# Two-layer max-aggregating graph network with residual and normalised node output

A Trainium2 kernel in raw Bass, and a series of changes to it. Each change is traced through the code, then its result is given.

The kernel walks 98 groups of up to 512 edges or nodes in three phases; each_group unrolls the first SLOTS groups, runs two Fori loops split at SPLIT, and unrolls the last two groups. The first phase gathers x rows by src, multiplies them into messages and takes a running maximum per destination with tensor_tensor_scan over bars; the rows go to the DRAM tensor maxima. Beside that it counts destinations into a histogram, and its later groups start a lookup of src_last by one-hot matmuls (hot_rows, pick_rows, pick_columns), which the second phase finishes while it computes layer 2. The last phase gathers maxima by node_last, adds the root terms, applies the leaky slope, adds x and normalises. Every engine has its own stream, and explicit semaphores with counted thresholds order all reuse of the slot and pair buffers.

## The inputs

The reference program's inputs, by name, type and shape:

~~~text
x: float32 [50000, 96]
src: int32 [50000]
dst: int32 [50000]
edge_attr_32: float32 [50000, 32]
L0_gnn_W1_msg: float32 [96, 96]
L0_gnn_W1_edge: float32 [32, 96]
L0_gnn_W1_root: float32 [96, 96]
L0_gnn_b1: float32 [96]
L0_gnn_W2_msg: float32 [96, 96]
L0_gnn_W2_edge: float32 [32, 96]
L0_gnn_W2_root: float32 [96, 96]
L0_gnn_b2: float32 [96]
~~~

## The kernel

This version passes the check below. Parts that the changes do not touch are left out, as marked.

~~~python
from contextlib import ExitStack
import concourse.bass as bass
from concourse import mybir
NODES = 50000
EDGES = 50000
D = 96
DE = 32
P = 128
U = 4
GROUP = P * U
GROUPS = -(-NODES // GROUP)
LAST_PARTS = (NODES - (GROUPS - 1) * GROUP) // U
SLOTS = 4
LOOPS = GROUPS // SLOTS
COLS = GROUPS * U
HP = 125
HT = EDGES // HP
HSTEPS = 8
HFIRST = 2
SPLIT = (HFIRST + HT // HSTEPS) // SLOTS
LOOKED1 = GROUPS - 1 - SPLIT * SLOTS + 1
ROWS2 = 2
COLS2 = COLS // ROWS2
SLOPE = 0.01
EPS = 1e-5
BARRED = -3.3895e38
assert EDGES == NODES and HP * HT == EDGES and LAST_PARTS * U + (GROUPS - 1) * GROUP == NODES
assert SPLIT * SLOTS == HFIRST + HT // HSTEPS and LOOKED1 + SPLIT * SLOTS == GROUPS
class Group:
    def __init__(self, i, j, late=False):
        self.i, self.j, self.late = i, j, late
        self.index = i * SLOTS + j
        self.static = isinstance(i, int)
        self.slot = j % SLOTS
        self.pair = j % 2
        self.parts = LAST_PARTS if self.static and self.index == GROUPS - 1 else P
        self.width = self.parts * U
        self.start = self.index * GROUP
        self.round = i + j // SLOTS
        self.pair_round = i * 2 + j // 2
    def back(self, n):
        if self.static and self.index < n:
            return None
        return Group(self.i, self.j - n, self.late)
    def on(self, n):
        if self.static and self.index + n >= GROUPS:
            return None
        return Group(self.i, self.j + n, self.late)
def each_group(eng, body, between=None):
    for j in range(SLOTS):
        body(Group(0, j))
    with eng.Fori(1, SPLIT) as i:
        for j in range(SLOTS):
            body(Group(i, j))
    if between:
        between()
    with eng.Fori(SPLIT, LOOPS) as i:
        for j in range(SLOTS):
            body(Group(i, j, True))
    for j in range(LOOPS * SLOTS, GROUPS):
        body(Group(0, j, True))
def build_gnn(nc, x, src, dst, attr, w1_msg, w1_edge, w1_root, b1, w2_msg, w2_edge, w2_root, b2, out):
    f32, bf16 = mybir.dt.float32, mybir.dt.bfloat16
    i32, i16 = mybir.dt.int32, mybir.dt.int16
    ALU, ACT, AX = mybir.AluOpType, mybir.ActivationFunctionType, mybir.AxisListType
    barred = nc.dram_tensor("barred", (EDGES,), bf16, kind="Internal").ap()
    src_rows = nc.dram_tensor("src_rows", (GROUPS * GROUP,), bf16, kind="Internal").ap()
    maxima = nc.dram_tensor("maxima", (EDGES + P, 2 * D), f32, kind="Internal").ap()
    src_side = nc.dram_tensor("src_side", (GROUPS, P, GROUP), f32, kind="Internal").ap()
    maxima_halves = maxima.rearrange("e (h d) -> (e h) d", h=2)
    def group_rows(array, g):
        return array[bass.ds(g.start, g.width), :].rearrange("(p u) d -> p u d", u=U)
    def side_of(g, first, last):
        return src_side[bass.ds(g.index, 1), first:last, 0:g.width].rearrange("o p c -> (o p) c")
    with ExitStack() as ctx:
        def make(stack):
            def sb(name, shape, dt=f32):
                return stack.enter_context(nc.sbuf_tensor(name, shape, dt))
            def ps(name, shape, dt=f32):
                return stack.enter_context(nc.psum_tensor(name, shape, dt))
            def sem(name):
                return stack.enter_context(nc.semaphore(name))
            return sb, ps, sem
        sb, ps, sem = make(ctx)
        ident = sb("ident", [P, P])
        w1 = sb("w1", [P, D])
        w2 = sb("w2", [P, D])
        root1 = sb("root1", [D, D])
        root2 = sb("root2", [D + 1, D])
        bias1 = sb("bias1", [D, 1])
        node_last = sb("node_last", [P, COLS], i32)
        with ExitStack() as edges:
            sb, ps, sem = make(edges)
            bars = sb("bars", [D, EDGES], bf16)
            src_last = sb("src_last", [P, COLS + U])
            src_col = sb("src_col", [P, COLS])
            iota = sb("iota", [P, COLS], i16)
            row_of = sb("row_of", [P, ROWS2])
            high = sb("high", [P, GROUPS, U], bf16)
            low = sb("low", [P, GROUPS, U], bf16)
            src_row = [sb(f"src_row{n}", [P, GROUP], bf16) for n in range(2)]
            src_hot = sb("src_hot", [P, ROWS2, GROUP], bf16)
            unused = sb("unused", [P, U, COLS2])
            picked = ps("picked", [P, U, 256])
            src_row_loaded = [sem(f"src_row_loaded{n}") for n in range(2)]
            src_hot_ready, picked_ready, looked_up = sem("src_hot_ready"), sem("picked_ready"), sem("looked_up")
            def load_src_row(sp, m):
                if not m.static or m.index >= 2:
                    sp.wait_ge(src_hot_ready, m.index - 1)
                sp.dma_start(src_row[m.pair][:, :], src_rows[bass.ds(m.start, GROUP)].partition_broadcast(P))\
                    .then_inc(src_row_loaded[m.pair], 16)
            def hot_rows(dve, m):
                dve.wait_ge(src_row_loaded[m.pair], (m.pair_round + 1) * 16)
                if not m.static or m.index >= 1:
                    dve.wait_ge(picked_ready, m.index)
                for k in range(ROWS2):
                    last = nc.vector.tensor_scalar(src_hot[:, k, :], src_row[m.pair][:, :], row_of[:, k:k + 1],
                                                   None, ALU.is_equal)
                last.then_inc(src_hot_ready, 1)
            def pick_rows(pe, m):
                pe.wait_ge(src_hot_ready, m.index + 1)
                if not m.static or m.index >= 1:
                    pe.wait_ge(looked_up, m.index)
                for u in range(U):
                    for k in range(ROWS2):
                        for part in (high, low):
                            last = nc.tensor.matmul(picked[:, u, 0:COLS2], src_hot[:, k, u:GROUP:U],
                                                    part[:, k:GROUPS:ROWS2, :], start=(k == 0 and part is high),
                                                    stop=(k == ROWS2 - 1 and part is low))
                last.then_inc(picked_ready, 1)
            def pick_columns(dve, m):
                dve.wait_ge(picked_ready, m.index + 1)
                for u in range(U):
                    last = nc.vector.scalar_tensor_tensor(
                        out=unused[:, u, :], in0=iota[:, 0:COLS2], scalar=src_col[:, bass.ds(m.index * U + u, 1)],
                        in1=picked[:, u, 0:COLS2], op0=ALU.is_equal, op1=ALU.mult,
                        accum_out=src_last[:, bass.ds(m.index * U + u, 1)])
                last.then_inc(looked_up, 1)
            def running_maximum(g, scan, messages):
                prev = g.back(1)
                first = 0.0 if prev is None else scan[prev.pair][:, GROUP - 1:GROUP]
                return nc.vector.tensor_tensor_scan(scan[g.pair][:, 0:g.width], bars[:, bass.ds(g.start, g.width)],
                                                    messages[:, 0:g.width], first, ALU.add, ALU.max)
            with ExitStack() as phase:
                sb, ps, sem = make(phase)
                WIDE = D + DE
# ... lines 147 to 208 left out
                def _(sp):
                    def load(g):
                        if g.back(SLOTS):
                            sp.wait_ge(gathered[g.slot], g.round * 64)
                        sp.dma_start(index[g.slot][0:g.parts, :],
                                     src[bass.ds(g.start, g.width)].rearrange("(p u) -> p u", u=U))\
                            .then_inc(index_loaded[g.slot], 16)
                        if g.static and g.index == 0:
                            sp.dma_start(dst_i[:, :], dst.rearrange("(p t) -> p t", t=HT)).then_inc(dst_loaded, 16)
# ... lines 218 to 226 left out
                    def load_bars(g):
                        if g.back(SLOTS):
                            sp.wait_ge(scanned, g.index - SLOTS + 1)
                        sp.dma_start(bars[:, bass.ds(g.start, g.width)],
                                     barred[bass.ds(g.start, g.width)].partition_broadcast(D))\
                            .then_inc(bars_loaded[g.slot], 16)
                    def body(g):
                        if not g.static or g.index >= SLOTS:
                            load(g)
                            load_bars(g)
                        elif g.index == 0:
                            for j in range(SLOTS):
                                load(Group(0, j))
                            sp.wait_ge(bar_stored, 16)
                            for j in range(SLOTS):
                                load_bars(Group(0, j))
                            whole = (GROUPS - 1) * GROUP
                            sp.dma_start(src_all[:, 0:COLS - U].rearrange("p (g u) -> p g u", u=U),
                                         src[0:whole].rearrange("(g p u) -> p g u", p=P, u=U))\
                                .then_inc(src_all_loaded, 16)
                            sp.wait_ge(const_ready, 7)
                            sp.dma_start(src_all[0:LAST_PARTS, COLS - U:COLS],
                                         src[whole:EDGES].rearrange("(p u) -> p u", u=U))\
                                .then_inc(src_all_loaded, 16)
                            sp.wait_ge(made, 1)
                            sp.dma_start(maxima[EDGES:EDGES + P, :], zero[:, :]).then_inc(zero_stored, 16)
                            sp.wait_ge(code_stored, 32)
                        if g.late and not (g.static and g.index == GROUPS - 1):
                            load_src_row(sp, Group(g.i, g.j - SPLIT * SLOTS + 1))
                    each_group(sp, body, between=lambda: load_src_row(sp, Group(0, 0)))
# ... lines 257 to 261 left out
                def _(pool):
                    p = nc.gpsimd
                    p.memset(ident[:, :], 0.0).then_inc(const_ready, 1)
                    p.iota(iota[:, :], pattern=[[1, COLS]], base=0, channel_multiplier=0,
                           allow_small_or_imprecise_dtypes=True).then_inc(const_ready, 1)
                    p.iota(iota_rows[:, :, :], pattern=[[1, P], [0, HSTEPS]], base=0, channel_multiplier=0,
                           allow_small_or_imprecise_dtypes=True).then_inc(const_ready, 1)
                    p.iota(none_i[:, :], pattern=[[0, 1]], base=EDGES, channel_multiplier=1).then_inc(const_ready, 1)
                    p.memset(before[:, :], 1.0).then_inc(const_ready, 1)
                    p.memset(src_all[:, COLS - U:COLS], 0).then_inc(const_ready, 1)
                    p.memset(src_last[:, COLS:COLS + U], 0.0).then_inc(const_ready, 1)
                    pool.wait_ge(const_ready, 7)
                    p.affine_select(out=ident[:, :], in_=ident[:, :], compare_op=ALU.not_equal, fill=1.0,
                                    base=0, pattern=[[-1, P]], channel_multiplier=1).then_inc(ident_ready, 1)
                    def body(g):
                        pool.wait_ge(index_loaded[g.slot], (g.round + 1) * 16)
                        if g.back(SLOTS):
                            pool.wait_ge(transposed, g.index - SLOTS + 1)
                        pool.sem_inc(pool_step, 1)
                        for u in range(U):
                            p.indirect_dma_start(
                                item[g.slot][0:g.parts, u, 0:D], None, x[:, :],
                                bass.IndirectOffsetOnAxis(ap=index[g.slot][0:g.parts, u:u + 1], axis=0),
                            ).then_inc(gathered[g.slot], 16)
                        if g.static and g.index == 0:
                            p.memset(zero[:, :], 0.0).then_inc(made, 1)
                            for n in range(2):
                                p.memset(rows[n][:, :, D:2 * D], 0.0).then_inc(halves_cleared, 1)
                            p.memset(ones[:, :], 1.0).then_inc(ident_ready, 1)
                            p.affine_select(out=before[:, :], in_=before[:, :], compare_op=ALU.is_gt, fill=0.0,
                                            base=0, pattern=[[1, P]], channel_multiplier=-1).then_inc(ident_ready, 1)
                    each_group(pool, body)
                @block.tensor
                def _(pe):
                    def arrive(g):
                        pe.wait_ge(gathered[g.slot], (g.round + 1) * 64)
                        pe.wait_ge(attr_loaded[g.slot], (g.round + 1) * 16)
                        if g.back(2):
                            pe.wait_ge(feat_ready, g.index - 1)
                        for u in range(U):
                            last = nc.tensor.transpose(item_t[g.pair][:, u:g.width:U], item[g.slot][0:g.parts, u, :],
                                                       ident[0:g.parts, 0:g.parts])
                        last.then_inc(transposed, 1)
                    def products(g):
                        pe.wait_ge(feat_ready, g.index + 1)
# ... lines 307 to 314 left out
                    def go_back(g):
# ... lines 316 to 318 left out
                        for u in range(U):
                            last = nc.tensor.transpose(rows_t[0:g.parts, u, :], scan[g.pair][:, u:g.width:U],
                                                       ident[0:D, 0:D])
                        last.then_inc(rows_back, 1)
                    def count(b):
                        first = b.static and b.index == 0
                        for k in range(HSTEPS):
                            pe.wait_ge(hot_ready, b.index * HSTEPS + k + 1)
                            last = nc.tensor.matmul(hist[:, :], rows_hot[b.pair][:, :, k], cols_hot[b.pair][:, k, :],
                                                    start=(first and k == 0), stop=False, skip_group_check=True)
                        last.then_inc(hot_used, 1)
                    def body(g):
                        arrive(g)
                        if not g.late and g.back(HFIRST + 1):
                            count(g.back(HFIRST + 1))
                        if g.late and not (g.static and g.index == GROUPS - 1):
                            pick_rows(pe, Group(g.i, g.j - SPLIT * SLOTS))
                        if g.back(1):
                            go_back(g.back(1))
                        products(g)
# ... lines 339 to 351 left out
                    go_back(Group(0, GROUPS - 1))
                @block.vector
                def _(dve):
                    done = [0]
                    def chain(instruction):
                        done[0] += 1
                        instruction.then_inc(step, 1)
                        dve.wait_ge(step, done[0])
                    v = nc.vector
                    chain(v.memset(dst_prev[0:1, 0:1], -1))
                    v.memset(zeros[:, :], 0.0)
                    dve.wait_ge(dst_loaded, 48)
                    chain(v.tensor_tensor(dst_prev[:, :], dst_i[:, :], dst_prev[:, :], ALU.not_equal))
                    v.tensor_scalar(bar[:, :], dst_prev[:, :], BARRED, None, ALU.mult).then_inc(bar_ready, 1)
                    v.tensor_scalar(code_a[:, :], dst_i[:, :], 2, P - 1, ALU.logical_shift_right, ALU.bitwise_and)
                    v.tensor_scalar(code_b[:, :], dst_i[:, :], 9, 2, ALU.logical_shift_right, ALU.logical_shift_left)
                    chain(v.tensor_scalar(code_c[:, :], dst_i[:, :], U - 1, None, ALU.bitwise_and))
                    chain(v.tensor_copy(row_code[:, :], code_a[:, :]))
                    chain(v.tensor_tensor(col_code[:, :], code_b[:, :], code_c[:, :], ALU.add))
                    dve.wait_ge(src_loaded, 16)
                    chain(v.tensor_scalar(code_a[:, :], src_i[:, :], 2, ROWS2 * P - 1,
                                          ALU.logical_shift_right, ALU.bitwise_and))
                    v.tensor_copy(src_code[:, :], code_a[:, :]).then_inc(code_ready, 1)
                    dve.wait_ge(const_ready, 7)
                    chain(v.tensor_copy(none[:, :], none_i[:, :]))
                    v.tensor_scalar(none1[:, :], none[:, :], 1.0, None, ALU.add)
                    for k in range(ROWS2):
                        v.tensor_scalar(row_of[:, k:k + 1], none[:, :], float(k * P - EDGES), None, ALU.add)
                    def one_hots(b):
                        if b.back(2):
                            dve.wait_ge(hot_used, b.index - 1)
                        codes = row_code[:, bass.ds(b.index * HSTEPS, HSTEPS)]
                        v.tensor_tensor(rows_hot[b.pair][:, :, :], iota_rows[:, :, :],
# ... lines 385 to 389 left out
                    def body(g):
                        dve.wait_ge(transposed, g.index + 1)
                        if g.back(2):
                            dve.wait_ge(roots_ready, g.index - 1)
                            dve.wait_ge(side_stored[g.pair], g.pair_round * 32)
                        v.tensor_copy(feat[g.pair][:, 0:g.width], item_t[g.pair][:, 0:g.width]).then_inc(feat_ready, 1)
                        if not g.late and g.back(HFIRST):
                            one_hots(g.back(HFIRST))
                        if g.late:
                            m = Group(g.i, g.j - SPLIT * SLOTS)
                            if not (g.static and g.index == GROUPS - 1):
                                pick_columns(dve, m)
                                hot_rows(dve, m.on(1))
                        dve.wait_ge(bars_loaded[g.slot], (g.round + 1) * 16)
                        dve.wait_ge(messages_ready, g.index + 1)
                        if g.back(1):
                            dve.wait_ge(scanned, g.index)
                        if g.back(2):
                            dve.wait_ge(rows_back, g.index - 1)
                        running_maximum(g, scan, messages).then_inc(scanned, 1)
                    def finish_counts():
                        dve.wait_ge(hot_used, HT // HSTEPS)
                        chain(v.tensor_copy(counts[:, :, :], hist[:, :].rearrange("p (g u) -> p g u", u=U)))
                        v.tensor_reduce(row_sum[:, :], counts[:, :, :], AX.X, ALU.add).then_inc(row_sums, 1)
                        v.tensor_scalar(filled[:, :, :], counts[:, :, :], 0.0, None, ALU.is_gt)
                        dve.wait_ge(src_all_loaded, 32)
# ... lines 416 to 424 left out
                        add = v.tensor_tensor(base[:, :], base[:, :], two[:, 0:GROUPS], ALU.add)
                        add.then_inc(sums_read, 1)
                        dve.wait_ge(sums_read, 1)
                        chain(v.tensor_tensor(cum[:, :, 0], counts[:, :, 0], base[:, :], ALU.add))
# ... lines 429 to 442 left out
                def _(act):
# ... lines 444 to 454 left out
                    act.dma_start(src_rows[EDGES:GROUPS * GROUP].rearrange("(p t) -> p t", p=16),
                                  src_code[0:16, 0:(GROUPS * GROUP - EDGES) // 16]).then_inc(code_stored, 16)
                    act.wait_ge(weights_loaded, 16 * 8)
                    def sides(g):
                        act.wait_ge(roots_ready, g.index + 1)
                        if g.back(2):
                            act.wait_ge(side_stored[g.pair], g.pair_round * 32)
                        s.activation(side[g.pair][:, 0:g.width], roots[:, 0:g.width], ACT.Identity,
                                     bias=bias1[:, :]).then_inc(side_ready, 1)
# ... lines 464 to 469 left out
                    def store_rows(g):
                        act.wait_ge(rows_ready, g.index + 1)
                        act.dma_start(group_rows(maxima, g), rows[g.pair][0:g.parts, :, :])\
                            .then_inc(rows_stored[g.pair], 16)
# ... lines 474 to 479 left out
                    def body(g):
                        if g.back(1):
                            row_copy(g.back(1))
                            if g.static and g.index == 1:
                                act.wait_ge(halves_cleared, 2)
                            store_rows(g.back(1))
                        sides(g)
                        store_side(g)
# ... lines 488 to 490 left out
            with ExitStack() as phase:
# ... lines 492 to 510 left out
                def _(sp):
                    def body(g):
                        if g.back(SLOTS):
                            sp.wait_ge(messages_ready, g.index - SLOTS + 1)
                        sp.dma_start(feat[g.slot][:, 0:g.width], side_of(g, 0, P))\
                            .then_inc(side_loaded[g.slot], 16)
                        if not g.late:
                            load_src_row(sp, Group(g.i, g.j + LOOKED1))
                    each_group(sp, body)
                    for n in range(2):
                        sp.wait_ge(rows_stored[n], 16 * (GROUPS // 2))
                @block.gpsimd
                def _(pool):
                    def body(g):
                        pool.wait_ge(index_ready, g.index + 1)
                        if g.back(SLOTS):
                            pool.wait_ge(transposed, g.index - SLOTS + 1)
                        pool.sem_inc(pool_step, 1)
                        for u in range(U):
                            nc.gpsimd.indirect_dma_start(
                                item[g.slot][0:g.parts, u, :], None, maxima_halves[:, :],
                                bass.IndirectOffsetOnAxis(ap=index[g.slot][0:g.parts, u:u + 1], axis=0),
                            ).then_inc(gathered[g.slot], 16)
                    each_group(pool, body)
                @block.tensor
                def _(pe):
                    def arrive(g):
                        pe.wait_ge(gathered[g.slot], (g.round + 1) * 64)
                        if g.back(2):
                            pe.wait_ge(summed, g.index - 1)
                        for u in range(U):
                            last = nc.tensor.transpose(item_t[g.pair][:, u:g.width:U], item[g.slot][0:g.parts, u, :],
                                                       ident[0:g.parts, 0:g.parts])
                        last.then_inc(transposed, 1)
                    def products(g):
                        pe.wait_ge(feat_ready, g.index + 1)
                        if g.back(1):
                            pe.wait_ge(scanned, g.index)
                        nc.tensor.matmul(messages[:, 0:g.width], w2[:, :], feat[g.slot][:, 0:g.width],
                                         start=True, stop=True).then_inc(messages_ready, 1)
                    def go_back(g):
                        pe.wait_ge(scanned, g.index + 1)
                        if g.back(1):
                            pe.wait_ge(rows_ready, g.index)
                        for u in range(U):
                            last = nc.tensor.transpose(rows_t[0:g.parts, u, :], scan[g.pair][:, u:g.width:U],
                                                       ident[0:D, 0:D])
                        last.then_inc(rows_back, 1)
                    def body(g):
                        arrive(g)
                        if not g.late:
                            pick_rows(pe, Group(g.i, g.j + LOOKED1 - 1))
                        if g.back(1):
                            go_back(g.back(1))
                        products(g)
                    each_group(pe, body, between=lambda: pick_rows(pe, Group(0, GROUPS - 1)))
                    go_back(Group(0, GROUPS - 1))
                @block.vector
                def _(dve):
                    v = nc.vector
                    def take_index(g):
                        if g.back(SLOTS):
                            dve.wait_ge(gathered[g.slot], g.round * 64)
                        v.tensor_scalar(index[g.slot][0:g.parts, :], src_last[0:g.parts, bass.ds(g.index * U, U)],
                                        2.0, None, ALU.mult).then_inc(index_ready, 1)
                    def body(g):
                        if g.on(3):
                            take_index(g.on(3))
                        dve.wait_ge(transposed, g.index + 1)
                        dve.wait_ge(side_loaded[g.slot], (g.round + 1) * 16)
                        v.tensor_tensor(feat[g.slot][0:D, 0:g.width], item_t[g.pair][:, 0:g.width],
                                        feat[g.slot][0:D, 0:g.width], ALU.add).then_inc(summed, 1)
                        dve.wait_ge(summed, g.index + 1)
                        v.scalar_tensor_tensor(out=feat[g.slot][0:D, 0:g.width], in0=feat[g.slot][0:D, 0:g.width],
                                               scalar=SLOPE, in1=feat[g.slot][0:D, 0:g.width],
                                               op0=ALU.mult, op1=ALU.max).then_inc(feat_ready, 1)
                        if not g.late:
                            pick_columns(dve, Group(g.i, g.j + LOOKED1 - 1))
                            hot_rows(dve, Group(g.i, g.j + LOOKED1))
                        dve.wait_ge(messages_ready, g.index + 1)
                        if g.back(1):
                            dve.wait_ge(scanned, g.index)
                        if g.back(2):
                            dve.wait_ge(rows_back, g.index - 1)
                        running_maximum(g, scan, messages).then_inc(scanned, 1)
                    dve.wait_ge(looked_up, LOOKED1 - 1)
                    for j in range(3):
                        take_index(Group(0, j))
                    each_group(dve, body, between=lambda: pick_columns(dve, Group(0, GROUPS - 1)))
                @block.scalar
                def _(act):
                    s = nc.scalar
                    def body(g):
                        act.wait_ge(rows_back, g.index + 1)
                        if g.back(2):
                            act.wait_ge(rows_stored[g.pair], g.pair_round * 16)
                        s.activation(rows[g.pair][0:g.parts, :, :], rows_t[0:g.parts, :, :], ACT.Copy)\
                            .then_inc(rows_ready, 1)
                        act.wait_ge(rows_ready, g.index + 1)
                        act.dma_start(group_rows(maxima[:, D:2 * D], g), rows[g.pair][0:g.parts, :, :])\
                            .then_inc(rows_stored[g.pair], 16)
                    each_group(act, body)
        with ExitStack() as phase:
# ... lines 614 to 622 left out
            result = [sb(f"result{n}", [P, U, D]) for n in range(2)]
            stats = [sb(f"stats{n}", [P, U, 6]) for n in range(2)]
            mean_var = [sb(f"mean_var{n}", [P, U, 2]) for n in range(2)]
            std = [sb(f"std{n}", [P, U]) for n in range(2)]
            rstd = [sb(f"rstd{n}", [P, U]) for n in range(2)]
            eps = sb("eps", [P, 1])
            x_t = [ps(f"x_t{n}", [D, GROUP]) for n in range(2)]
            pre1 = [ps(f"pre1_{n}", [D, GROUP]) for n in range(2)]
            pre2 = [ps(f"pre2_{n}", [P, U, D]) for n in range(2)]
            index_loaded = [sem(f"index_loaded_n{n}") for n in range(SLOTS)]
            x_loaded = [sem(f"x_loaded_n{n}") for n in range(SLOTS)]
            gathered = [sem(f"gathered_n{n}") for n in range(SLOTS)]
            const_ready, x_transposed, x_ready = sem("const_ready"), sem("x_transposed"), sem("x_ready")
            pre1_ready, c1_ready = sem("pre1_ready"), sem("c1_ready")
            biased_ready, scaled_ready = sem("biased_ready"), sem("scaled_ready")
            pre2_ready, c2_ready = sem("pre2_ready"), sem("c2_ready")
            y_ready, stats_ready, var_ready = sem("y_ready"), sem("stats_ready"), sem("var_ready")
            std_ready, rstd_ready, result_ready = sem("std_ready"), sem("rstd_ready"), sem("result_ready")
            result_stored = [sem(f"result_stored{n}") for n in range(2)]
            pool_step, dve_step = sem("pool_step_n"), sem("dve_step")
            block = phase.enter_context(nc.Block())
            @block.sync
            def _(sp):
                def body(g):
                    if g.back(SLOTS):
                        sp.wait_ge(gathered[g.slot], g.round * 64)
                    sp.dma_start(index[g.slot][0:g.parts, :], node_last[0:g.parts, bass.ds(g.index * U, U)])\
                        .then_inc(index_loaded[g.slot], 16)
                    if g.back(SLOTS):
                        sp.wait_ge(y_ready, g.index - SLOTS + 1)
                    sp.dma_start(xs[g.slot][0:g.parts, :, :], group_rows(x, g)).then_inc(x_loaded[g.slot], 16)
                each_group(sp, body)
                for n in range(2):
                    sp.wait_ge(result_stored[n], 16 * (GROUPS // 2))
            @block.gpsimd
            def _(pool):
                def body(g):
                    pool.wait_ge(index_loaded[g.slot], (g.round + 1) * 16)
                    if g.back(SLOTS):
                        pool.wait_ge(pre2_ready, g.index - SLOTS + 1)
                    pool.sem_inc(pool_step, 1)
                    for u in range(U):
                        nc.gpsimd.indirect_dma_start(
                            item[g.slot][0:g.parts, u, :], None, maxima[:, :],
                            bass.IndirectOffsetOnAxis(ap=index[g.slot][0:g.parts, u:u + 1], axis=0),
                        ).then_inc(gathered[g.slot], 16)
                each_group(pool, body)
            @block.tensor
            def _(pe):
                def x_columns(g):
                    pe.wait_ge(x_loaded[g.slot], (g.round + 1) * 16)
                    if g.back(2):
                        pe.wait_ge(x_ready, g.index - 1)
                    for u in range(U):
                        last = nc.tensor.transpose(x_t[g.pair][:, u:g.width:U], xs[g.slot][0:g.parts, u, :],
                                                   ident[0:g.parts, 0:g.parts])
                    last.then_inc(x_transposed, 1)
                def layer1(g):
                    pe.wait_ge(x_ready, g.index + 1)
                    if g.back(2):
                        pe.wait_ge(biased_ready, g.index - 1)
                    nc.tensor.matmul(pre1[g.pair][:, 0:g.width], root1[:, :], x_cols[g.pair][:, 0:g.width],
                                     start=True, stop=False)
                    pe.wait_ge(gathered[g.slot], (g.round + 1) * 64)
                    for u in range(U):
                        last = nc.tensor.matmul(pre1[g.pair][:, u:g.width:U], item[g.slot][0:g.parts, u, 0:D],
                                                ident[0:g.parts, 0:g.parts], start=False, stop=(u == U - 1))
                    last.then_inc(pre1_ready, 1)
                def layer2(g):
                    pe.wait_ge(c1_ready, g.index + 1)
                    if g.back(2):
                        pe.wait_ge(c2_ready, g.index - 1)
                    nc.tensor.matmul(pre2[g.pair][0:g.parts, :, :], ident[0:g.parts, 0:g.parts],
                                     item[g.slot][0:g.parts, :, D:2 * D], start=True, stop=False)
                    for u in range(U):
                        last = nc.tensor.matmul(pre2[g.pair][0:g.parts, u, :], c1[g.pair][:, u:g.width:U],
                                                root2[:, :], start=False, stop=(u == U - 1))
                    last.then_inc(pre2_ready, 1)
                def body(g):
                    if g.on(1):
                        x_columns(g.on(1))
                    layer1(g)
                    if g.back(1):
                        layer2(g.back(1))
                x_columns(Group(0, 0))
                each_group(pe, body)
                layer2(Group(0, GROUPS - 1))
            @block.vector
            def _(dve):
                v = nc.vector
                def leak1(g):
                    dve.wait_ge(biased_ready, g.index + 1)
                    if g.back(2):
                        dve.wait_ge(pre2_ready, g.index - 1)
                    v.scalar_tensor_tensor(out=c1[g.pair][0:D, 0:g.width], in0=biased[g.pair][:, 0:g.width],
                                           scalar=SLOPE, in1=biased[g.pair][:, 0:g.width],
                                           op0=ALU.mult, op1=ALU.max).then_inc(c1_ready, 1)
                def moments(g):
                    dve.wait_ge(scaled_ready, g.index + 1)
                    v.scalar_tensor_tensor(out=c2[g.pair][0:g.parts, :, :], in0=pre2[g.pair][0:g.parts, :, :],
                                           scalar=1.0, in1=c2[g.pair][0:g.parts, :, :],
                                           op0=ALU.mult, op1=ALU.max).then_inc(c2_ready, 1)
                    dve.wait_ge(c2_ready, g.index + 1)
                    if g.back(2):
                        dve.wait_ge(result_ready, g.index - 1)
                    v.tensor_tensor(y[g.pair][0:g.parts, :, :], c2[g.pair][0:g.parts, :, :],
                                    xs[g.slot][0:g.parts, :, :], ALU.add).then_inc(y_ready, 1)
                    dve.wait_ge(y_ready, g.index + 1)
                    for u in range(U):
                        last = v.bn_stats(stats[g.pair][0:g.parts, u, :], y[g.pair][0:g.parts, u, :])
                    last.then_inc(stats_ready, 1)
                    dve.wait_ge(stats_ready, g.index + 1)
                    dve.sem_inc(dve_step, 1)
                    for u in range(U):
                        last = v.bn_aggr(mean_var[g.pair][0:g.parts, u, :], stats[g.pair][0:g.parts, u, :])
                    last.then_inc(var_ready, 1)
                def normalize(g):
                    dve.wait_ge(std_ready, g.index + 1)
                    v.reciprocal(rstd[g.pair][0:g.parts, :], std[g.pair][0:g.parts, :]).then_inc(rstd_ready, 1)
                    dve.wait_ge(rstd_ready, g.index + 1)
                    if g.back(2):
                        dve.wait_ge(result_stored[g.pair], g.pair_round * 16)
                    for u in range(U):
                        last = v.tensor_scalar(result[g.pair][0:g.parts, u, :], y[g.pair][0:g.parts, u, :],
                                               mean_var[g.pair][0:g.parts, u, 0:1], rstd[g.pair][0:g.parts, u:u + 1],
                                               ALU.subtract, ALU.mult)
                    last.then_inc(result_ready, 1)
                def body(g):
                    leak1(g)
                    if g.back(2):
                        normalize(g.back(2))
                    if g.back(1):
                        moments(g.back(1))
                v.memset(eps[:, :], EPS).then_inc(const_ready, 1)
                for n in range(2):
                    v.memset(c1[n][D:D + 1, :], 1.0).then_inc(const_ready, 1)
                each_group(dve, body)
                normalize(Group(0, GROUPS - 2))
                moments(Group(0, GROUPS - 1))
                normalize(Group(0, GROUPS - 1))
            @block.scalar
            def _(act):
                s = nc.scalar
                def x_copy(g):
                    act.wait_ge(x_transposed, g.index + 1)
                    if g.back(2):
                        act.wait_ge(pre1_ready, g.index - 1)
                    s.activation(x_cols[g.pair][:, 0:g.width], x_t[g.pair][:, 0:g.width], ACT.Copy)\
                        .then_inc(x_ready, 1)
                def bias(g):
                    act.wait_ge(pre1_ready, g.index + 1)
                    if g.back(2):
                        act.wait_ge(c1_ready, g.index - 1)
                    s.activation(biased[g.pair][:, 0:g.width], pre1[g.pair][:, 0:g.width], ACT.Identity,
                                 bias=bias1[:, :]).then_inc(biased_ready, 1)
                def scale(g):
                    act.wait_ge(pre2_ready, g.index + 1)
                    if g.back(2):
                        act.wait_ge(y_ready, g.index - 1)
                    s.activation(c2[g.pair][0:g.parts, :, :], pre2[g.pair][0:g.parts, :, :], ACT.Copy,
                                 scale=SLOPE).then_inc(scaled_ready, 1)
                def root(g):
                    act.wait_ge(var_ready, g.index + 1)
                    if g.back(2):
                        act.wait_ge(rstd_ready, g.index - 1)
                    s.activation(std[g.pair][0:g.parts, :], mean_var[g.pair][0:g.parts, :, 1], ACT.Sqrt,
                                 bias=eps[0:g.parts, :]).then_inc(std_ready, 1)
                def store(g):
                    act.wait_ge(result_ready, g.index + 1)
                    act.dma_start(group_rows(out, g), result[g.pair][0:g.parts, :, :])\
                        .then_inc(result_stored[g.pair], 16)
                def body(g):
                    if g.on(1):
                        x_copy(g.on(1))
                    bias(g)
                    if g.back(2):
                        root(g.back(2))
                    if g.back(1):
                        scale(g.back(1))
                    if g.back(3):
                        store(g.back(3))
                act.wait_ge(const_ready, 3)
                x_copy(Group(0, 0))
                each_group(act, body)
                root(Group(0, GROUPS - 2))
                scale(Group(0, GROUPS - 1))
                root(Group(0, GROUPS - 1))
                for j in range(GROUPS - 3, GROUPS):
                    store(Group(0, j))
_INS = ["x", "src", "dst", "edge_attr_32", "L0_gnn_W1_msg", "L0_gnn_W1_edge", "L0_gnn_W1_root", "L0_gnn_b1",
        "L0_gnn_W2_msg", "L0_gnn_W2_edge", "L0_gnn_W2_root", "L0_gnn_b2"]
def kernel(**inputs):
# ... lines 815 to 820 left out
    for name in _INS:
        a = _np.ascontiguousarray(inputs[name])
        arrays[f"in_{name}"] = a
        args.append(nc.dram_tensor(f"in_{name}", a.shape, _mybir.dt.from_np(a.dtype), kind="ExternalInput").ap())
    args.append(nc.dram_tensor("out_0", (NODES, D), _mybir.dt.float32, kind="ExternalOutput").ap())
# ... lines 826 to 828 left out
~~~

## The check

Each version is built for the chip and then run in the instruction-level simulator with its race detector on. The run must end, and the outputs must be finite and agree with the reference within bounds. A version can fail by a data race (a PSUM bank conflict among them), a semaphore race, a deadlock, NaN or inf, wrong values, a read of memory that it has not written, or a refusal by the build. The simulator fills memory that was never written with NaN and refuses most reads of bytes that still belong to an earlier tile.

## Change 1, to the kernel above

~~~diff
--- before.py
+++ after.py
@@ -10,13 +10,13 @@
 GROUP = P * U
 GROUPS = -(-NODES // GROUP)
 LAST_PARTS = (NODES - (GROUPS - 1) * GROUP) // U
-SLOTS = 4
+SLOTS = 8
 LOOPS = GROUPS // SLOTS
 COLS = GROUPS * U
 HP = 125
 HT = EDGES // HP
 HSTEPS = 8
-HFIRST = 2
+HFIRST = 6
 SPLIT = (HFIRST + HT // HSTEPS) // SLOTS
 LOOKED1 = GROUPS - 1 - SPLIT * SLOTS + 1
 ROWS2 = 2
@@ -37,7 +37,7 @@
         self.width = self.parts * U
         self.start = self.index * GROUP
         self.round = i + j // SLOTS
-        self.pair_round = i * 2 + j // 2
+        self.pair_round = i * (SLOTS // 2) + j // 2
     def back(self, n):
         if self.static and self.index < n:
             return None
@@ -98,27 +98,26 @@
             row_of = sb("row_of", [P, ROWS2])
             high = sb("high", [P, GROUPS, U], bf16)
             low = sb("low", [P, GROUPS, U], bf16)
-            src_row = [sb(f"src_row{n}", [P, GROUP], bf16) for n in range(2)]
+            src_row = [sb(f"src_row{n}", [P, GROUP], bf16) for n in range(SLOTS)]
             src_hot = sb("src_hot", [P, ROWS2, GROUP], bf16)
             unused = sb("unused", [P, U, COLS2])
             picked = ps("picked", [P, U, 256])
-            src_row_loaded = [sem(f"src_row_loaded{n}") for n in range(2)]
+            src_row_loaded = [sem(f"src_row_loaded{n}") for n in range(SLOTS)]
             src_hot_ready, picked_ready, looked_up = sem("src_hot_ready"), sem("picked_ready"), sem("looked_up")
             def load_src_row(sp, m):
-                if not m.static or m.index >= 2:
-                    sp.wait_ge(src_hot_ready, m.index - 1)
-                sp.dma_start(src_row[m.pair][:, :], src_rows[bass.ds(m.start, GROUP)].partition_broadcast(P))\
-                    .then_inc(src_row_loaded[m.pair], 16)
+                sp.wait_ge(src_hot_ready, m.index + 1)
+                sp.dma_start(src_row[m.slot][:, :], src_rows[bass.ds(m.start, GROUP)].partition_broadcast(P))\
+                    .then_inc(src_row_loaded[m.slot], 16)
             def hot_rows(dve, m):
-                dve.wait_ge(src_row_loaded[m.pair], (m.pair_round + 1) * 16)
+                dve.wait_ge(src_row_loaded[m.slot], (m.round + 1) * 16)
                 if not m.static or m.index >= 1:
                     dve.wait_ge(picked_ready, m.index)
                 for k in range(ROWS2):
-                    last = nc.vector.tensor_scalar(src_hot[:, k, :], src_row[m.pair][:, :], row_of[:, k:k + 1],
+                    last = nc.vector.tensor_scalar(src_hot[:, k, :], src_row[m.slot][:, :], row_of[:, k:k + 1],
                                                    None, ALU.is_equal)
                 last.then_inc(src_hot_ready, 1)
             def pick_rows(pe, m):
-                pe.wait_ge(src_hot_ready, m.index + 1)
+                pe.wait_ge(src_hot_ready, SLOTS + m.index + 1)
                 if not m.static or m.index >= 1:
                     pe.wait_ge(looked_up, m.index)
                 for u in range(U):
@@ -358,6 +357,7 @@
                         instruction.then_inc(step, 1)
                         dve.wait_ge(step, done[0])
                     v = nc.vector
+                    dve.sem_inc(src_hot_ready, SLOTS)
                     chain(v.memset(dst_prev[0:1, 0:1], -1))
                     v.memset(zeros[:, :], 0.0)
                     dve.wait_ge(dst_loaded, 48)
@@ -643,14 +643,18 @@
             block = phase.enter_context(nc.Block())
             @block.sync
             def _(sp):
-                def body(g):
+                def load_index(g):
                     if g.back(SLOTS):
                         sp.wait_ge(gathered[g.slot], g.round * 64)
                     sp.dma_start(index[g.slot][0:g.parts, :], node_last[0:g.parts, bass.ds(g.index * U, U)])\
                         .then_inc(index_loaded[g.slot], 16)
+                def body(g):
+                    if g.on(1):
+                        load_index(g.on(1))
                     if g.back(SLOTS):
                         sp.wait_ge(y_ready, g.index - SLOTS + 1)
                     sp.dma_start(xs[g.slot][0:g.parts, :, :], group_rows(x, g)).then_inc(x_loaded[g.slot], 16)
+                load_index(Group(0, 0))
                 each_group(sp, body)
                 for n in range(2):
                     sp.wait_ge(result_stored[n], 16 * (GROUPS // 2))
~~~

The change doubles SLOTS to eight, raises HFIRST to six, gives src_row SLOTS buffers behind an initial dve.sem_inc on src_hot_ready, and loads the last phase's index one group ahead. Two things are to be checked: whether the src_hot_ready thresholds in load_src_row and pick_rows both account for that increment, and whether pair_round, SPLIT and the static first count hold for the new constants.

`dve.sem_inc(src_hot_ready, SLOTS)` adds 8 before any other vector work, and each hot_rows adds 1. load_src_row waits for m.index + 1. Groups 0 to 7 pass on the 8 alone; group m from 8 on needs hot_rows 0 to m - 8, the last of which read the same src_row[m.slot]. pick_rows waits for `SLOTS + m.index + 1`, the 8 plus hot_rows 0 to m, and hot_rows(m) needs its src_row load and picked_ready at m, from pick_rows(m - 1). Both thresholds carry the 8, and no circle forms.

SPLIT is (6 + 50) / 8 = 7 and LOOKED1 is 97 - 56 + 1 = 42, so both asserts hold. pair_round is i * 4 + j // 2, half of index i * 8 + j rounded down. count begins at group HFIRST + 1 = 7, the last of the eight unrolled groups, so b is static with index 0 and start is set once. one_hots runs at groups 6 to 55, which gives b = 0 to 49. The constants hold.

In the last phase, load_index takes group 0 before the loop and groups 1 to 97 from the body, each reuse after gathered[g.slot] reaches g.round * 64. In body g that is the gather of group g - 7, which needs no load that sync has still to issue.

Verdict: it passes the check.

Result: the version passed the check.

## Change 2, to the kernel above

This one passes the check and is taken as given; a later change starts from it.

~~~diff
--- before.py
+++ after.py
@@ -88,7 +88,7 @@
         root1 = sb("root1", [D, D])
         root2 = sb("root2", [D + 1, D])
         bias1 = sb("bias1", [D, 1])
-        node_last = sb("node_last", [P, COLS], i32)
+        node_last = sb("node_last", [P, COLS + U], i32)
         with ExitStack() as edges:
             sb, ps, sem = make(edges)
             bars = sb("bars", [D, EDGES], bf16)
@@ -244,7 +244,7 @@
                             sp.dma_start(src_all[:, 0:COLS - U].rearrange("p (g u) -> p g u", u=U),
                                          src[0:whole].rearrange("(g p u) -> p g u", p=P, u=U))\
                                 .then_inc(src_all_loaded, 16)
-                            sp.wait_ge(const_ready, 7)
+                            sp.wait_ge(const_ready, 8)
                             sp.dma_start(src_all[0:LAST_PARTS, COLS - U:COLS],
                                          src[whole:EDGES].rearrange("(p u) -> p u", u=U))\
                                 .then_inc(src_all_loaded, 16)
@@ -270,7 +270,8 @@
                     p.memset(before[:, :], 1.0).then_inc(const_ready, 1)
                     p.memset(src_all[:, COLS - U:COLS], 0).then_inc(const_ready, 1)
                     p.memset(src_last[:, COLS:COLS + U], 0.0).then_inc(const_ready, 1)
-                    pool.wait_ge(const_ready, 7)
+                    p.memset(node_last[:, COLS:COLS + U], 0).then_inc(const_ready, 1)
+                    pool.wait_ge(const_ready, 8)
                     p.affine_select(out=ident[:, :], in_=ident[:, :], compare_op=ALU.not_equal, fill=1.0,
                                     base=0, pattern=[[-1, P]], channel_multiplier=1).then_inc(ident_ready, 1)
                     def body(g):
@@ -372,7 +373,7 @@
                     chain(v.tensor_scalar(code_a[:, :], src_i[:, :], 2, ROWS2 * P - 1,
                                           ALU.logical_shift_right, ALU.bitwise_and))
                     v.tensor_copy(src_code[:, :], code_a[:, :]).then_inc(code_ready, 1)
-                    dve.wait_ge(const_ready, 7)
+                    dve.wait_ge(const_ready, 8)
                     chain(v.tensor_copy(none[:, :], none_i[:, :]))
                     v.tensor_scalar(none1[:, :], none[:, :], 1.0, None, ALU.add)
                     for k in range(ROWS2):
@@ -629,7 +630,7 @@
             x_t = [ps(f"x_t{n}", [D, GROUP]) for n in range(2)]
             pre1 = [ps(f"pre1_{n}", [D, GROUP]) for n in range(2)]
             pre2 = [ps(f"pre2_{n}", [P, U, D]) for n in range(2)]
-            index_loaded = [sem(f"index_loaded_n{n}") for n in range(SLOTS)]
+            index_ready = sem("index_ready_n")
             x_loaded = [sem(f"x_loaded_n{n}") for n in range(SLOTS)]
             gathered = [sem(f"gathered_n{n}") for n in range(SLOTS)]
             const_ready, x_transposed, x_ready = sem("const_ready"), sem("x_transposed"), sem("x_ready")
@@ -645,10 +646,6 @@
             def _(sp):
                 def body(g):
                     if g.back(SLOTS):
-                        sp.wait_ge(gathered[g.slot], g.round * 64)
-                    sp.dma_start(index[g.slot][0:g.parts, :], node_last[0:g.parts, bass.ds(g.index * U, U)])\
-                        .then_inc(index_loaded[g.slot], 16)
-                    if g.back(SLOTS):
                         sp.wait_ge(y_ready, g.index - SLOTS + 1)
                     sp.dma_start(xs[g.slot][0:g.parts, :, :], group_rows(x, g)).then_inc(x_loaded[g.slot], 16)
                 each_group(sp, body)
@@ -657,7 +654,7 @@
             @block.gpsimd
             def _(pool):
                 def body(g):
-                    pool.wait_ge(index_loaded[g.slot], (g.round + 1) * 16)
+                    pool.wait_ge(index_ready, g.index + 1)
                     if g.back(SLOTS):
                         pool.wait_ge(pre2_ready, g.index - SLOTS + 1)
                     pool.sem_inc(pool_step, 1)
@@ -710,6 +707,11 @@
             @block.vector
             def _(dve):
                 v = nc.vector
+                def take_index(g):
+                    if g.back(SLOTS):
+                        dve.wait_ge(gathered[g.slot], g.round * 64)
+                    v.tensor_scalar(index[g.slot][0:g.parts, :], node_last[0:g.parts, bass.ds(g.index * U, U)],
+                                    0, None, ALU.add).then_inc(index_ready, 1)
                 def leak1(g):
                     dve.wait_ge(biased_ready, g.index + 1)
                     if g.back(2):
@@ -748,6 +750,8 @@
                                                ALU.subtract, ALU.mult)
                     last.then_inc(result_ready, 1)
                 def body(g):
+                    if g.on(3):
+                        take_index(g.on(3))
                     leak1(g)
                     if g.back(2):
                         normalize(g.back(2))
@@ -756,6 +760,8 @@
                 v.memset(eps[:, :], EPS).then_inc(const_ready, 1)
                 for n in range(2):
                     v.memset(c1[n][D:D + 1, :], 1.0).then_inc(const_ready, 1)
+                for j in range(3):
+                    take_index(Group(0, j))
                 each_group(dve, body)
                 normalize(Group(0, GROUPS - 2))
                 moments(Group(0, GROUPS - 1))
@@ -794,9 +800,9 @@
                 def body(g):
                     if g.on(1):
                         x_copy(g.on(1))
+                    if g.back(2):
+                        root(g.back(2))
                     bias(g)
-                    if g.back(2):
-                        root(g.back(2))
                     if g.back(1):
                         scale(g.back(1))
                     if g.back(3):
~~~

## Change 3, on top of change 2

~~~diff
--- before.py
+++ after.py
@@ -760,8 +760,6 @@
                 v.memset(eps[:, :], EPS).then_inc(const_ready, 1)
                 for n in range(2):
                     v.memset(c1[n][D:D + 1, :], 1.0).then_inc(const_ready, 1)
-                for j in range(3):
-                    take_index(Group(0, j))
                 each_group(dve, body)
                 normalize(Group(0, GROUPS - 2))
                 moments(Group(0, GROUPS - 1))
@@ -800,9 +798,9 @@
                 def body(g):
                     if g.on(1):
                         x_copy(g.on(1))
+                    bias(g)
                     if g.back(2):
                         root(g.back(2))
-                    bias(g)
                     if g.back(1):
                         scale(g.back(1))
                     if g.back(3):
~~~

The change removes the three take_index calls that precede the last phase's vector loop and puts bias before root again in the scalar body. Two things are to be checked: whether index_ready at g.index + 1 means that index[g.slot] holds group g's entries, and whether the waits of bias, root and leak1 form no cycle in the restored order.

The first take_index is now the one in vector body 0, for g.on(3), group 3. It writes index[3], has no wait because a static index below 4 has no back(SLOTS), and brings index_ready to 1. On gpsimd, group 0 waits for index_ready at 1, passes, and issues `indirect_dma_start` with offsets from index[0]. In this phase index[0] is first written by take_index of group 4 in vector body 1, which waits for gathered[0] at 64, that is, for group 0's four gathers. The read therefore always comes before the write. The phase opens after the `edges` stack, which held bars, has closed, so the gather takes bytes of an earlier tensor as indices.

In scalar body g, bias(g) waits for pre1_ready at g + 1 and for leak1(g - 2). root(g - 2) waits for moments(g - 2), in vector body g - 1, whose leak1 needs bias(g - 1). pre1_ready comes from layer1(g), whose own waits, like the rest, lead back to earlier scalar bodies, so there is no cycle.

A second fault lies later: groups 3 to 98 add 96, while group 96 waits for 97. Group 0 is met first.

Verdict: it reads memory that it has not written, or goes out of bounds.

Result: the version read memory that it had not written, or went out of bounds.

~~~text
RuntimeError: Attempt to read data for sbuf tensor index_n0 (id: 88) accessed memory that's potentially conflicting with
  - bars (line 78, 
~~~

## Change 4, on top of change 1

~~~diff
--- before.py
+++ after.py
@@ -10,13 +10,13 @@
 GROUP = P * U
 GROUPS = -(-NODES // GROUP)
 LAST_PARTS = (NODES - (GROUPS - 1) * GROUP) // U
-SLOTS = 8
+SLOTS = 4
 LOOPS = GROUPS // SLOTS
 COLS = GROUPS * U
 HP = 125
 HT = EDGES // HP
 HSTEPS = 8
-HFIRST = 6
+HFIRST = 2
 SPLIT = (HFIRST + HT // HSTEPS) // SLOTS
 LOOKED1 = GROUPS - 1 - SPLIT * SLOTS + 1
 ROWS2 = 2
@@ -37,7 +37,7 @@
         self.width = self.parts * U
         self.start = self.index * GROUP
         self.round = i + j // SLOTS
-        self.pair_round = i * (SLOTS // 2) + j // 2
+        self.pair_round = i * 2 + j // 2
     def back(self, n):
         if self.static and self.index < n:
             return None
@@ -117,7 +117,7 @@
                                                    None, ALU.is_equal)
                 last.then_inc(src_hot_ready, 1)
             def pick_rows(pe, m):
-                pe.wait_ge(src_hot_ready, SLOTS + m.index + 1)
+                pe.wait_ge(src_hot_ready, m.index + 1)
                 if not m.static or m.index >= 1:
                     pe.wait_ge(looked_up, m.index)
                 for u in range(U):
~~~

The change returns SLOTS, HFIRST and pair_round to their four-slot values and lowers pick_rows' src_hot_ready threshold to m.index + 1, keeping dve.sem_inc(src_hot_ready, SLOTS). Two things are to be checked: whether load_src_row refills src_row[m.slot] only after hot_rows has read its previous group, and whether src_hot_ready at m.index + 1 means that hot_rows has written src_hot for group m.

With SLOTS at 4, src_row has four buffers and `dve.sem_inc(src_hot_ready, SLOTS)` starts the semaphore at 4. load_src_row waits for m.index + 1. Groups 0 to 3 pass on the 4; group m from 4 on needs m - 3 hot_rows calls, groups 0 to m - 4, and group m - 4 is the previous reader of src_row[m.slot]. The refill is ordered. pair_round, i * 2 + j // 2, and SPLIT, 13, also suit four slots.

pick_rows waits for m.index + 1 on the same semaphore. For group 0 that is 1, and the value is already 4 with no hot_rows done. The wait on looked_up is at 0. So in tensor body 52, once arrive has passed, the first matmul reads `src_hot[:, k, u:GROUP:U]` with nothing that holds it behind hot_rows of group 0, the first writer of src_hot. The buffer is read unwritten.

The same shortfall of 4 goes on: at group m the threshold proves only m - 3 hot_rows calls. looked_up at m shows only that pick_columns(m - 1) is over, and hot_rows(m) comes after that on the vector engine. Later groups could then match the rows of an earlier group.

Verdict: it reads memory that it has not written, or goes out of bounds.

Result: the version read memory that it had not written, or went out of bounds.

~~~text
RuntimeError: Attempt to read data for sbuf tensor src_hot (id: 24) accessed memory that's uninitialized
~~~
